# A change to a kernel

A Trainium2 kernel in Tile for eight cores. Each change is traced through the code before it is run; then its result is given, and at the end why.

## The inputs

From the reference program:

~~~python
kernel_name = 'mk_xattn_ffn_d1_seqx_r8_136057'
~~~

The reference program's inputs, by name, type and shape, before any split over the cores:

~~~text
x: bfloat16 [16, 128, 256]
ctx_1024: bfloat16 [16, 128, 128]
fside_BxSx2_0: bfloat16 [16, 128, 2]
L0_xattn_Wq: bfloat16 [256, 256]
L0_xattn_Wkv: bfloat16 [128, 512]
L0_xattn_Wout: bfloat16 [256, 256]
L0_xattn_bout: bfloat16 [256]
L0_ffn_W1: bfloat16 [1024, 256]
L0_ffn_b1: bfloat16 [1024]
L0_ffn_W2: bfloat16 [256, 1024]
L0_ffn_b2: bfloat16 [256]
L0_ffn_s_act1: bfloat16 [1]
L0_ffn_s_act2: bfloat16 [1]
~~~

## The kernel

This version passes the check below.

~~~python
import math
import concourse.bass as bass
from concourse import mybir
from concourse.libnrt import PhysicalAddress, get_dma_mask_from_physical, logical_to_physical_core_id
F32 = mybir.dt.float32
BF16 = mybir.dt.bfloat16
I32 = mybir.dt.int32
I16 = mybir.dt.int16
ALU = mybir.AluOpType
ACTF = mybir.ActivationFunctionType
AX = mybir.AxisListType
MAGIC = 1.5 * 2.0**23
NB = 2
CORES = ("core_a", "core_b", "hbm")
GROUPS = [list(range(8))]
SCALE = 1.0 / math.sqrt(8.0)
DEN_LO, DEN_HI = 1e-15, 1e15
def input_shard_spec():
    return {
        "x": (CORES, None, None),
        "ctx_1024": (CORES, None, None),
        "fside_BxSx2_0": (CORES, None, None),
        "L0_ffn_W1": (CORES, None),
        "L0_ffn_W2": (None, CORES),
    }
def kernel(tc, ins, outs):
    nc = tc.nc
    x, ctx, pos = ins["x"], ins["ctx_1024"], ins["fside_BxSx2_0"]
    Wq, Wkv, Wout, bout = (ins["L0_xattn_" + k] for k in ("Wq", "Wkv", "Wout", "bout"))
    W1, b1, W2, b2 = (ins["L0_ffn_" + k] for k in ("W1", "b1", "W2", "b2"))
    s1, s2 = ins["L0_ffn_s_act1"], ins["L0_ffn_s_act2"]
    out = outs[0]
    v, act, pool, pe = nc.vector, nc.scalar, nc.gpsimd, nc.tensor
    with (
        tc.tile_pool(name="sb", bufs=1) as sb,
        tc.tile_pool(name="work", bufs=2) as wk,
        tc.tile_pool(name="psl", bufs=1, space=bass.MemoryType.PSUM) as psl,
        tc.tile_pool(name="psm", bufs=1, space=bass.MemoryType.PSUM) as psm,
    ):
        def T(shape, dt, name):
            return sb.tile(shape, dt, name=name)
        lgn = [0]
        def lg_tile(shape, dt, name):
            lgn[0] += 1
            return psl.tile(shape, dt, name=f"{name}_{lgn[0]}", offset=4096 * (lgn[0] % 2))
        def mm_ps(shape, dt, name, bank="M"):
            if bank == "lg":
                return lg_tile(shape, dt, name)
            return psm.tile(shape, dt, name=name, tag="bank" + bank)
        x_sb = T([128, NB, 256], BF16, "x_sb")
        ctx_sb = T([128, NB, 128], BF16, "ctx_sb")
        pos_sb = T([128, NB, 2], BF16, "pos_sb")
        wq_sb = T([128, 2, 256], BF16, "wq_sb")
        wkv_sb = T([128, 512], BF16, "wkv_sb")
        wo_sb = T([128, 2, 256], BF16, "wo_sb")
        w12 = T([128, 2, 256], BF16, "w12")
        b1_sb = T([8, 128], BF16, "b1_sb")
        b2_sb = T([128, 256], BF16, "b2_sb")
        bo_sb = T([128, 256], BF16, "bo_sb")
        ss = T([128, 2], BF16, "ss")
        ident = T([128, 128], BF16, "ident")
        m16 = T([128, 4, 4], BF16, "m16")
        m4 = T([128, 4], BF16, "m4")
        mask = T([128, 4, 128], BF16, "mask")
        neg192 = T([128, 256], BF16, "neg192")
        neg128 = T([128, 128], BF16, "neg128")
        ones_row = T([2, 128], BF16, "ones_row")
        ones = T([128, 128], BF16, "ones")
        c3 = T([128, 256], BF16, "c3")
        c128 = T([128, 1], F32, "c128")
        c192 = T([128, 1], F32, "c192")
        magic = T([128, 2], F32, "magic")
        mhalf = T([128, 1], F32, "mhalf")
        s24 = T([24, 3, 8], BF16, "s24")
        s8 = T([24, 8], BF16, "s8")
        sel = T([24, 8, 128], BF16, "sel")
        vaug = T([128, NB, 32, 9], BF16, "vaug")
        avs, avt = {}, {}
        def av_bank(b, bank, bank3=None):
            n = 24 if bank3 else 32
            av = mm_ps([128, n, 9], F32, f"av{b}", bank)
            avs[b] = [av[:, 8 * i:8 * i + 8] for i in range(n // 8)]
            avt[b] = [(0, n, av)]
        def av_bank3(b, bank):
            av = mm_ps([128, 8, 9], F32, f"avl{b}", bank)
            avs[b].append(av)
            avt[b].append((24, 32, av))
        def av_of(b, lo, hi):
            for a, z, tl in avt[b]:
                if a <= lo and hi <= z:
                    return tl[:, lo - a:hi - a]
        def constants():
            v.memset(neg192[:], -192.0)
            v.memset(neg128[:], -128.0)
            pool.memset(ident[:], 1.0)
            pool.affine_select(out=ident[:], in_=ident[:], pattern=[[-1, 128]], base=0,
                               channel_multiplier=1, compare_op=ALU.is_equal, fill=0.0)
            v.memset(m16[:], 1.0)
            pool.affine_select(out=m16[:], in_=m16[:], pattern=[[-32, 4], [-8, 4]], base=0,
                               channel_multiplier=1, compare_op=ALU.is_ge, fill=0.0)
            pool.affine_select(out=m16[:], in_=m16[:], pattern=[[32, 4], [8, 4]], base=7,
                               channel_multiplier=-1, compare_op=ALU.is_ge, fill=0.0)
            v.memset(ones_row[:], 1.0)
            v.memset(c128[:], 128.0)
            v.memset(c192[:], 192.0)
            v.memset(magic[:, 0:1], MAGIC)
            v.memset(magic[:, 1:2], -MAGIC)
            v.memset(mhalf[:], -0.5)
            v.memset(vaug[:, :, :, 8:9], 1.0)
            v.memset(s24[:], 1.0)
            pool.affine_select(out=s24[:], in_=s24[:], pattern=[[-8, 3], [-1, 8]], base=0,
                               channel_multiplier=1, compare_op=ALU.is_equal, fill=0.0)
            v.tensor_reduce(out=m4[:], in_=m16[:].rearrange("p g j -> p j g"), axis=AX.X, op=ALU.max)
            pool.tensor_copy(mask[:], m4[:].unsqueeze(2).to_broadcast([128, 4, 128]))
            v.tensor_reduce(out=s8[:], in_=s24[:].rearrange("p i t -> p t i"), axis=AX.X, op=ALU.max)
        def dm(n, bank="M"):
            warm(n, mm_ps([128, 256], F32, "dm", bank)[:])
        def dmlg(n):
            warm(n, lg_tile([128, 256], F32, "dml")[:])
        def warm(n, dst):
            for _ in range(n):
                pe.matmul(dst, lhsT=neg128[:], rhs=neg192[:], start=True, stop=True)
        ang = T([128, NB, 2, 2, 2, 2], F32, "ang")
        angk = T([128, NB, 2, 8], F32, "angk")
        sck = T([128, NB, 2, 16, 8], BF16, "sck")
        scq = T([128, NB, 2, 16, 8], BF16, "scq")
        def angles():
            pos_bc = pos_sb[:].unsqueeze(3).to_broadcast([128, NB, 2, 2])
            for c in range(2):
                for f in range(2):
                    v.tensor_scalar(out=ang[:, :, c, :, f], in0=pos_bc, scalar1=(1.0, 0.01)[f] / (2 * math.pi),
                                    scalar2=(0.25, 0.0)[c], op0=ALU.mult, op1=ALU.add)
            angv = ang[:].rearrange("n b c p f s -> n b c (p f s)")
            v.tensor_scalar(out=angk[:], in0=angv, scalar1=MAGIC, scalar2=-MAGIC, op0=ALU.add, op1=ALU.add)
            v.tensor_tensor(out=angk[:], in0=angv, in1=angk[:], op=ALU.subtract)
            for b in range(NB):
                act.activation(sck[:, b], angk[:, b].unsqueeze(2).to_broadcast([128, 2, 16, 8]), ACTF.Sin, scale=2 * math.pi)
        def scale_tables(eng, b):
            eng.tensor_scalar(out=scq[:, b], in0=sck[:, b], scalar1=rstd[:, b:b + 1], scalar2=None, op0=ALU.mult)
        xn = T([128, NB, 256], BF16, "xn")
        mv = T([128, NB, 2], F32, "mv")
        rstd = T([128, NB], F32, "rstd")
        sts = T([128, NB, 6], F32, "sts")
        def ln1_aggr(b):
            v.bn_aggr(mv[:, b], sts[:, b])
        def ln1_rstd(b):
            v.tensor_scalar(out=rstd[:, b:b + 1], in0=mv[:, b, 1:2], scalar1=1e-5, scalar2=None, op0=ALU.add)
            pool.tensor_tensor(out=rstd[:, b:b + 1], in0=rstd[:, b:b + 1], in1=mhalf[:], op=ALU.pow)
        def ln1(b):
            ln1_aggr(b)
            ln1_rstd(b)
        def center(eng, b):
            eng.tensor_scalar(out=xn[:, b], in0=x_sb[:, b], scalar1=mv[:, b, 0:1], scalar2=None, op0=ALU.subtract)
        tabs = T([128, NB, 2, 2, 128], BF16, "tabs")
        xT = T([128, NB, 2, 128], BF16, "xT")
        cT = T([128, NB, 128], BF16, "cT")
        kblk = T([128, NB, 2, 4, 128], BF16, "kblk")
        qprod = T([128, NB, 2, 2, 128], BF16, "qprod")
        kprod = T([128, NB, 2, 2, 128], BF16, "kprod")
        kr = T([128, NB, 2, 128], BF16, "kr")
        wks = T([128, 256], BF16, "wks")
        wqs = T([128, 512], BF16, "wqs")
        wq_flat = wq_sb[:].rearrange("p k m -> p (k m)")
        def swap(eng, dst, src, s):
            d = dst.rearrange("p (m s) -> p m s", s=2)[:, :, s:s + 1]
            o = src.rearrange("p (m s) -> p m s", s=2)[:, :, 1 - s:2 - s]
            if s == 0:
                eng.tensor_scalar(out=d, in0=o, scalar1=-1.0, scalar2=None, op0=ALU.mult)
            else:
                eng.tensor_copy(d, o)
        def tables(b, which, bank="M"):
            tps = mm_ps([128, len(which), 2, 128], BF16, f"tabps{b}{which[0]}", bank)
            for n, i in enumerate(which):
                for c in range(2):
                    pe.transpose(tps[:, n, c], (scq, sck)[i][:, b, c].rearrange("n r d -> n (r d)"), ident[:])
            return tps
        def k_tables(bank):
            tps = mm_ps([128, NB, 2, 128], BF16, "ktabps", bank)
            for b in range(NB):
                for c in range(2):
                    pe.transpose(tps[:, b, c], sck[:, b, c].rearrange("n r d -> n (r d)"), ident[:])
            return tps
        def x_transpose(b, bank="M"):
            xtp = mm_ps([128, 2, 128], BF16, f"xtp{b}", bank)
            for k in range(2):
                pe.transpose(xtp[:, k], xn[:, b, k * 128:(k + 1) * 128], ident[:])
            return xtp
        def k_proj(ps, b, t):
            for s in range(2):
                pe.matmul(ps[:, s], lhsT=(wkv_sb, wks)[s][:, t * 128:(t + 1) * 128], rhs=cT[:, b], start=True, stop=True)
        def q_proj(ps, b, t):
            for s in range(2):
                for k in range(2):
                    w = wq_flat if s == 0 else wqs[:]
                    pe.matmul(ps[:, s], lhsT=w[:, k * 256 + t * 128:k * 256 + (t + 1) * 128], rhs=xT[:, b, k],
                              start=(k == 0), stop=(k == 1))
        def rot(dst, ps, b, i, t, tab=None):
            v.tensor_tensor(out=dst[:, b, t], in0=ps, in1=tabs[:, b, i] if tab is None else tab, op=ALU.mult)
        def rot2(dst, ps, b, i):
            v.tensor_tensor(out=dst[:, b], in0=ps, in1=tabs[:, b, i].unsqueeze(1).to_broadcast([128, 2, 2, 128]), op=ALU.mult)
        qr = T([128, NB, 2, 128], BF16, "qr")
        def q_add(b, t0, t1):
            v.tensor_tensor(out=qr[:, b, t0:t1], in0=qprod[:, b, t0:t1, 0], in1=qprod[:, b, t0:t1, 1], op=ALU.add)
        def k_add(b, t0, t1, eng=v):
            eng.tensor_tensor(out=kr[:, b, t0:t1], in0=kprod[:, b, t0:t1, 0], in1=kprod[:, b, t0:t1, 1], op=ALU.add)
        def k_mask(eng, b, t0, t1):
            n = t1 - t0
            eng.tensor_tensor(out=kblk[:, b, t0:t1], in0=kr[:, b, t0:t1].unsqueeze(2).to_broadcast([128, n, 4, 128]),
                              in1=mask[:].unsqueeze(1).to_broadcast([128, n, 4, 128]), op=ALU.mult)
        def v_proj(b, bank="M"):
            vps = mm_ps([128, 256], F32, f"vps{b}", bank)
            pe.matmul(vps[:], lhsT=cT[:, b], rhs=wkv_sb[:, 256:512], start=True, stop=True)
            return vps
        def v_copy(eng, b, vps):
            (eng.tensor_copy if eng is v else eng.copy)(vaug[:, b, :, 0:8], vps[:].rearrange("n (h e) -> n h e", e=8))
        mx = T([128, 2], BF16, "mx")
        mxall = T([128, 8, 2], BF16, "mxall")
        wpay = T([128, 512], BF16, "wpay")
        w1a = T([128, 8, 256], BF16, "w1a")
        w2a = T([128, 8, 256], BF16, "w2a")
        sf = T([128, 2], F32, "sf")
        rsf = T([128, 2], F32, "rsf")
        s1sq = T([128, 2], F32, "s1sq")
        sw = T([128, 2], F32, "sw")
        inv = T([128, 2], F32, "inv")
        sc = T([128, 2], F32, "sc")
        isc = T([128, 2], F32, "isc")
        cc = T([128, 1], F32, "cc")
        b2f = T([128, 256], F32, "b2f")
        b1i = T([128, 8], F32, "b1i")
        b1p = T([128, 3, 8], BF16, "b1p")
        b1T = T([24, 128], BF16, "b1T")
        def bcast(dst, src, stream):
            with tc.collective(replica_groups=GROUPS, shared_outs=[dst], sems=1, stream=stream) as c:
                (recv,) = c.sems
                c.remote_dma_broadcast_einops(dst, src, remote_sem=recv, repeat="R p f -> S p R f")
                c.wait_inc(recv, 16, acquire=[dst])
        def absmax():
            bcast(mxall[:], mx[:], "mx")
        def absmax_w(i):
            v.tensor_reduce(out=mx[:, i:i + 1], in_=w12[:, i], axis=AX.X, op=ALU.max, apply_absolute_value=True)
        def scales_pre():
            pool.tensor_copy(sf[:], ss[:])
            pool.memset(ones[:], 1.0 / 128.0)
            pool.memset(c3[:], 3.0 / 256.0)
            pool.tensor_tensor(out=s1sq[:, 0:1], in0=sf[:, 0:1], in1=sf[:, 0:1], op=ALU.mult)
            pool.tensor_scalar(out=s1sq[:, 1:2], in0=s1sq[:, 0:1], scalar1=1e-5, scalar2=None, op0=ALU.mult)
        def scales_pre2():
            v.reciprocal(rsf[:], sf[:])
        wi = T([128, 2, 256], BF16, "wi")
        mx2 = T([128, 2], BF16, "mx2")
        m1 = T([2, 1], F32, "m1")
        md = T([2, 2], BF16, "md")
        def scale_a(bank="X"):
            v.tensor_reduce(out=mx2[:], in_=mxall[:].rearrange("p r w -> p w r"), axis=AX.X, op=ALU.max)
            mt = mm_ps([2, 128], BF16, "mt", bank)
            pe.transpose(mt[:], mx2[:], ident[:])
            return mt
        def scale_m1(mt):
            v.tensor_reduce(out=m1[:], in_=mt[:], axis=AX.X, op=ALU.max)
        def scale_md():
            v.tensor_scalar(out=md[:], in0=ident[0:2, 0:2], scalar1=m1[:], scalar2=None, op0=ALU.mult)
        def scale_b2(bank="X"):
            mbc = mm_ps([128, 2], F32, "mbc", bank)
            pe.matmul(mbc[:], lhsT=ones_row[:], rhs=md[:], start=True, stop=True)
            return mbc
        def scale_c(mbc):
            v.tensor_scalar(out=sw[:], in0=mbc[:], scalar1=1.0 / 7.0, scalar2=None, op0=ALU.mult)
            v.reciprocal(inv[:], sw[:])
        def quant():
            for i in range(2):
                v.tensor_scalar(out=wi[:, i], in0=w12[:, i], scalar1=inv[:, i:i + 1], scalar2=192.0, op0=ALU.mult, op1=ALU.add)
        def w_transpose(bank="X"):
            wps = mm_ps([128, 4, 128], BF16, "wps", bank)
            for i in range(2):
                for k in range(2):
                    pe.transpose(wps[:, 2 * i + k], wi[:, i, k * 128:(k + 1) * 128], ident[:])
            return wps
        def send_w(wps):
            v.tensor_scalar(out=wpay[:], in0=wps[:].rearrange("p i f -> p (i f)"), scalar1=-192.0, scalar2=None, op0=ALU.add)
            with tc.collective(replica_groups=GROUPS, shared_outs=[w1a[:], w2a[:]], sems=2, stream="w") as c:
                r1, r2 = c.sems
                c.remote_dma_broadcast_einops(w1a[:], wpay[:, 0:256], remote_sem=r1, repeat="R p f -> S p R f")
                c.remote_dma_broadcast_einops(w2a[:], wpay[:, 256:512], remote_sem=r2, repeat="R p f -> S p R f")
                c.wait_inc(r1, 16, acquire=[w1a[:]])
                c.wait_inc(r2, 16, acquire=[w2a[:]])
        def scales_post():
            v.tensor_tensor(out=sc[:], in0=sf[:], in1=sw[:], op=ALU.mult)
            v.tensor_tensor(out=cc[:], in0=sc[:, 0:1], in1=rsf[:, 1:2], op=ALU.mult)
            v.reciprocal(isc[:], sc[:])
        def b1_tr(bank="M"):
            b1t = mm_ps([128, 8], BF16, "b1t", bank)
            pe.transpose(b1t[:], b1_sb[:], ident[0:8, 0:8])
            return b1t
        def b1_cp(b1t):
            v.tensor_copy(b1i[:], b1t[:])
        def b1_steps(eng):
            def int1():
                eng.tensor_scalar(out=b1i[:], in0=b1i[:], scalar1=isc[:, 0:1], scalar2=2.0**31, op0=ALU.mult, op1=ALU.min)
            def int2():
                eng.tensor_scalar(out=b1i[:], in0=b1i[:], scalar1=-(2.0**31), scalar2=MAGIC, op0=ALU.max, op1=ALU.add)
            def int3():
                eng.tensor_scalar(out=b1i[:], in0=b1i[:], scalar1=-MAGIC, scalar2=None, op0=ALU.add)
            def part(i):
                return lambda: eng.tensor_copy(b1p[:, i], b1i[:])
            def rest(i):
                return lambda: eng.tensor_tensor(out=b1i[:], in0=b1i[:], in1=b1p[:, i], op=ALU.subtract)
            return [int1, int2, int3, part(0), rest(0), part(1), rest(1), part(2)]
        def b1_rows_t(bank="M"):
            ps = mm_ps([24, 128], BF16, "b1Tp", bank)
            pe.transpose(ps[:], b1p[:].rearrange("p i t -> p (i t)"), ident[:])
            return ps
        def b1_rows_c(ps):
            act.copy(b1T[:], ps[:])
        def b2_a():
            v.tensor_scalar(out=b2f[:], in0=b2_sb[:], scalar1=isc[:, 1:2], scalar2=-(2.0**31), op0=ALU.mult, op1=ALU.max)
        def b2_b():
            v.tensor_scalar(out=b2f[:], in0=b2f[:], scalar1=2.0**31, scalar2=MAGIC, op0=ALU.min, op1=ALU.add)
        def b2_c():
            act.activation(b2f[:], b2f[:], ACTF.Identity, bias=magic[:, 1:2])
        every = [[T([128, 4, 256], BF16, f"every{b}{h}") for h in range(2)] for b in range(NB)]
        all8 = T([128, 8, 256], BF16, "all8")
        fl2 = T([128, 2], BF16, "fl2")
        flall = T([128, 8, 2], BF16, "flall")
        at = T([128, NB, 32, 8], BF16, "at")
        rden = T([128, NB, 32], F32, "rden")
        atT = T([128, NB, 2, 128], BF16, "atT")
        wTs = [T([128, 8, 128], BF16, f"wT{i}") for i in range(8)]
        def norm_r(b, lo, hi):
            v.reciprocal(rden[:, b, lo:hi], av_of(b, lo, hi)[:, :, 8])
        def norm_m(b, lo, hi):
            v.tensor_tensor(out=at[:, b, lo:hi], in0=av_of(b, lo, hi)[:, :, 0:8],
                            in1=rden[:, b, lo:hi].unsqueeze(2).to_broadcast([128, hi - lo, 8]), op=ALU.mult)
        def norm(b, lo, hi):
            norm_r(b, lo, hi)
            norm_m(b, lo, hi)
        def at_transpose(b, t, bank="M"):
            ps = mm_ps([128, 128], BF16, "atT_ps", bank)
            pe.transpose(ps[:], at[:, b, 16 * t:16 * t + 16].rearrange("p h e -> p (h e)"), ident[:])
            return ps
        def at_transpose2(b, bank="M"):
            ps = mm_ps([128, 2, 128], BF16, "atT2_ps", bank)
            for t in range(2):
                pe.transpose(ps[:, t], at[:, b, 16 * t:16 * t + 16].rearrange("p h e -> p (h e)"), ident[:])
            return ps
        def at_copy2(b, ps):
            v.tensor_copy(atT[:, b], ps[:])
        def at_copy(b, t, ps):
            v.tensor_copy(atT[:, b, t], ps[:])
        split_q = set()
        def logits(b, gg, nwarm=0):
            lg = lg_tile([128, 2, 4, 128], F32, "lg")
            warm(nwarm, lg[:, 0, 0:2])
            for j in range(4):
                for g2 in range(2):
                    g = gg * 2 + g2
                    t, r = g // 4, g % 4
                    terms = [qprod[32 * r:32 * r + 32, b, t, s] for s in range(2)] if (b, t) in split_q else [qr[32 * r:32 * r + 32, b, t]]
                    for n, rhs in enumerate(terms):
                        pe.matmul(lg[:, g2, j], lhsT=kblk[32 * r:32 * r + 32, b, t, j], rhs=rhs,
                                  start=(n == 0), stop=(n == len(terms) - 1))
            return lg
        def expw(b, gg, lg):
            act.activation(wTs[4 * b + gg][:], lg[:].rearrange("p a j q -> p (a j) q"), ACTF.Exp, scale=SCALE)
        def av_mm(b, gg):
            for h8 in range(8):
                h = gg * 8 + h8
                pe.matmul(avs[b][gg][:, h8], lhsT=wTs[4 * b + gg][:, h8], rhs=vaug[:, b, h], start=True, stop=True)
        def attn_safe(b):
            av_bank(b, "P")
            for g in range(8):
                t, r = g // 4, g % 4
                lg = lg_tile([128, 4, 128], F32, "lgs")
                terms = [qprod[32 * r:32 * r + 32, b, t, s] for s in range(2)] if (b, t) in split_q else [qr[32 * r:32 * r + 32, b, t]]
                for n, lhsT in enumerate(terms):
                    pe.matmul(lg[:], lhsT=lhsT, rhs=kblk[32 * r:32 * r + 32, b, t], start=(n == 0), stop=(n == len(terms) - 1))
                mrow = wk.tile([128, 4], F32, name="mrow")
                v.tensor_reduce(out=mrow[:], in_=lg[:], axis=AX.X, op=ALU.max)
                ls = wk.tile([128, 4, 128], F32, name="ls")
                v.tensor_tensor(out=ls[:], in0=lg[:], in1=mrow[:].unsqueeze(2).to_broadcast([128, 4, 128]), op=ALU.subtract)
                wr = wk.tile([128, 4, 128], BF16, name="wr")
                act.activation(wr[:], ls[:], ACTF.Exp, scale=SCALE)
                wtp = mm_ps([128, 4, 128], BF16, "wtp")
                for j in range(4):
                    pe.transpose(wtp[:, j], wr[:, j], ident[:])
                wT = wk.tile([128, 4, 128], BF16, name="wTs")
                v.tensor_copy(wT[:], wtp[:])
                for j in range(4):
                    h = g * 4 + j
                    pe.matmul(av_of(b, h, h + 1)[:, 0], lhsT=wT[:, j], rhs=vaug[:, b, h], start=True, stop=True)
            norm(b, 0, 32)
            for t in range(2):
                at_copy(b, t, at_transpose(b, t))
        class S:
            pass
        def new_q():
            q = S()
            q.hq = {}
            return q
        def flag(b, q=None):
            q = q or new_q()
            rc = wk.tile([128, 32], F32, name="rc")
            pool.tensor_scalar(out=rc[:], in0=rden[:, b], scalar1=1.0 / DEN_HI, scalar2=1.0 / DEN_LO, op0=ALU.max, op1=ALU.min)
            pool.tensor_tensor(out=rc[:], in0=rc[:], in1=rden[:, b], op=ALU.subtract)
            q.rc = rc
            return q
        def flag2(q, b):
            v.tensor_reduce(out=fl2[:, b:b + 1], in_=q.rc[:], axis=AX.X, op=ALU.max, apply_absolute_value=True)
        def out_proj_pre(q, b, bank="X"):
            q.x2p = mm_ps([128, 256], F32, f"x2p{b}", bank)[:]
            pe.matmul(q.x2p, lhsT=ident[:], rhs=x_sb[:, b], start=True, stop=False)
            pe.matmul(q.x2p, lhsT=ones[:], rhs=bo_sb[:], start=False, stop=False)
        def out_proj_a(q, b):
            pe.matmul(q.x2p, lhsT=atT[:, b, 0], rhs=wo_sb[:, 0], start=False, stop=False)
        def out_proj_b(q, b):
            pe.matmul(q.x2p, lhsT=atT[:, b, 1], rhs=wo_sb[:, 1], start=False, stop=True)
        def ln2_st(q):
            q.st = wk.tile([128, 6], F32, name="st")
            v.bn_stats(q.st[:], q.x2p)
        def ln2_ag(q):
            q.mv2 = wk.tile([128, 2], F32, name="mv2")
            v.bn_aggr(q.mv2[:], q.st[:])
        def ln2_stats(q, b):
            ln2_st(q)
            ln2_ag(q)
        def ln2_rs_pool_a(q):
            q.rs = wk.tile([128, 1], F32, name="rs")
            v.tensor_scalar(out=q.rs[:], in0=q.mv2[:, 1:2], scalar1=s1sq[:, 0:1], scalar2=s1sq[:, 1:2], op0=ALU.mult, op1=ALU.add)
        def ln2_rs_pool_b(q):
            pool.tensor_tensor(out=q.rs[:], in0=q.rs[:], in1=mhalf[:], op=ALU.pow)
        def ln2_rs(q):
            mv2 = q.mv2
            rs = q.rs = wk.tile([128, 1], F32, name="rs")
            act.activation(rs[:], mv2[:, 1:2], ACTF.Ln, scale=s1sq[:, 0:1], bias=s1sq[:, 1:2])
            act.activation(rs[:], rs[:], ACTF.Exp, scale=-0.5)
        def ln2_center(q):
            q.xc = wk.tile([128, 256], F32, name="xc")
            v.tensor_scalar(out=q.xc[:], in0=q.x2p, scalar1=q.mv2[:, 0:1], scalar2=None, op0=ALU.subtract)
        def ln2_quant(q):
            q.xq = wk.tile([128, 256], BF16, name="xq")
            v.tensor_scalar(out=q.xq[:], in0=q.xc[:], scalar1=q.rs[:], scalar2=192.0, op0=ALU.mult, op1=ALU.add)
        def resid(q):
            q.x2b = wk.tile([128, 256], F32, name="x2b")
            v.scalar_tensor_tensor(out=q.x2b[:], in0=b2f[:], scalar=sc[:, 1:2], in1=q.x2p, op0=ALU.mult, op1=ALU.add)
        hpn = [0]
        def hp_bias(q):
            q.hp = []
            for hh in range(2):
                hp = psl.tile([128, 4, 128], F32, name=f"hp{hpn[0]}", offset=(2048, 6144, 4096, 0)[hpn[0] % 4])
                hpn[0] += 1
                pe.matmul(hp[:], lhsT=b1T[:], rhs=sel[:, 4 * hh:4 * hh + 4], start=True, stop=False)
                q.hp.append(hp)
        def xq_transpose(q, bank="M"):
            ps = mm_ps([128, 2, 128], F32, "xqT_ps", bank)
            pe.matmul(ps[:], lhsT=neg128[:], rhs=c3[:], start=True, stop=False)
            for k in range(2):
                pe.matmul(ps[:, k], lhsT=q.xq[:, k * 128:(k + 1) * 128], rhs=ident[:], start=False, stop=(k == 1))
            q.xqps = ps
        def xq_clip(q):
            q.xqT = wk.tile([128, 2, 128], BF16, name="xqT")
            v.tensor_scalar(out=q.xqT[:], in0=q.xqps[:], scalar1=-8.0, scalar2=7.0, op0=ALU.max, op1=ALU.min)
        def ffn1(q, hh):
            for t4 in range(4):
                for k in range(2):
                    pe.matmul(q.hp[hh][:, t4], lhsT=w1a[:, 4 * hh + t4, k * 128:(k + 1) * 128], rhs=q.xqT[:, k], start=False,
                              stop=(t4 == 3 and k == 1))
        def evac(q, t0, t1, eng):
            hp = q.hp[t0 // 4][:, t0 % 4:t0 % 4 + t1 - t0]
            hq = q.hq[t0] = wk.tile([128, t1 - t0, 128], I16, name=f"hq{t0}{t1}")
            if eng is act:
                act.activation(hq[:], hp, ACTF.Relu, scale=cc[:])
            else:
                v.tensor_scalar(out=hq[:], in0=hp, scalar1=cc[:], scalar2=0.0, op0=ALU.mult, op1=ALU.max)
        def clip(q, t0, lo, hi):
            if not hasattr(q, "hc"):
                q.hc = wk.tile([128, 8, 128], BF16, name="hc")
            v.tensor_scalar(out=q.hc[:, lo:hi], in0=q.hq[t0][:, lo - t0:hi - t0], scalar1=15.0, scalar2=None, op0=ALU.min)
        def ffn2_start(q, bank="Q"):
            q.op = mm_ps([128, 256], F32, "op", bank)
        def ffn2(q, ts, first=False, last=False):
            for n, t in enumerate(ts):
                pe.matmul(q.op[:], lhsT=q.hc[:, t], rhs=w2a[:, t], start=(first and n == 0), stop=(last and n == len(ts) - 1))
        def mine(q):
            q.mine = wk.tile([128, 256], BF16, name="mine")
            v.scalar_tensor_tensor(out=q.mine[:], in0=q.op[:], scalar=sc[:, 1:2], in1=q.x2b[:], op0=ALU.mult, op1=ALU.add)
        def store(b, lo, src):
            n = src.shape[1]
            nc.sync.dma_start(out=out.rearrange("(r b) n d -> n r b d", b=NB)[:, lo:lo + n, b], in_=src)
        final = {}
        def open_final():
            final["cm"] = tc.collective(replica_groups=GROUPS, shared_outs=[flall[:]] + [e[:] for eb in every for e in eb], sems=5, stream="fin")
            final["c"] = final["cm"].__enter__()
        def close_final():
            final["cm"].__exit__(None, None, None)
        def send_flags():
            c = final["c"]
            c.remote_dma_broadcast_einops(flall[:], fl2[:], remote_sem=c.sems[4], repeat="R p f -> S p R f")
            c.wait_inc(c.sems[4], 16, acquire=[flall[:]])
        def send(qs):
            c = final["c"]
            for arm in tc.SwitchCoreId([mybir.EngineType.Pool, mybir.EngineType.SP]):
                base = arm.logical - arm.logical % 8
                phys = [logical_to_physical_core_id(base + r, arm.node_id_4) for r in range(8)]
                masks = [get_dma_mask_from_physical(p, phys[0]) for p in phys]
                me = arm.logical % 8
                pa = PhysicalAddress.from_phys(phys[0], node_id=arm.node_id_4)
                for b, q in enumerate(qs):
                    if me != 0:
                        c.remote_dma(every[b][me // 4][:, me % 4], q.mine[:], remote_sem=c.sems[2 * b + me // 4],
                                     pid=pa.pnc, routing_id=pa.rid, dma_engine_mask=masks[me])
                        continue
                    store(b, 0, q.mine[:].unsqueeze(1))
                    for h in range(2):
                        lo = 1 - h
                        c.wait_inc(c.sems[2 * b + h], sum(bin(m).count("1") for m in masks[4 * h + lo:4 * h + 4]),
                                   acquire=[every[b][h][:]])
                        store(b, 4 * h + lo, every[b][h][:, lo:4])
        def finish(b):
            q = new_q()
            out_proj_pre(q, b)
            out_proj_a(q, b)
            out_proj_b(q, b)
            ln2_stats(q, b)
            ln2_center(q)
            ln2_rs(q)
            resid(q)
            ln2_quant(q)
            hp_bias(q)
            xq_transpose(q)
            xq_clip(q)
            for hh in range(2):
                ffn1(q, hh)
            for hh in range(2):
                evac(q, 4 * hh, 4 * hh + 4, act)
                clip(q, 4 * hh, 4 * hh, 4 * hh + 4)
            ffn2_start(q)
            ffn2(q, range(8), True, True)
            mine(q)
            bcast(all8[:], q.mine[:], f"b{b}")
            store(b, 0, all8[:])
        fl = T([128, 8], BF16, "fl")
        fb = T([128, 1], BF16, "fb")
        fi = T([1, 1], I32, "fi")
        def flags_or():
            v.tensor_tensor(out=fl[:], in0=flall[:, :, 0], in1=flall[:, :, 1], op=ALU.max)
            v.tensor_scalar(out=fl[:], in0=fl[:], scalar1=0.0, scalar2=None, op0=ALU.not_equal)
            v.tensor_reduce(out=fb[:], in_=fl[:], axis=AX.X, op=ALU.max)
        def flags_t(bank="M"):
            ftp = mm_ps([1, 128], BF16, "ftp", bank)
            pe.transpose(ftp[:], fb[:], ident[:])
            return ftp
        def flags_i(ftp):
            v.tensor_reduce(out=fi[:], in_=ftp[:], axis=AX.X, op=ALU.max)
        with tc.manual_schedule():
            nc.sync.dma_start(out=pos_sb[:], in_=pos.rearrange("b n d -> n b d"))
            nc.sync.dma_start(out=x_sb[:], in_=x.rearrange("b n d -> n b d"))
            nc.sync.dma_start(out=ctx_sb[:], in_=ctx.rearrange("b n d -> n b d"))
            nc.sync.dma_start(out=wkv_sb[:], in_=Wkv[:, :])
            nc.sync.dma_start(out=wq_sb[:], in_=Wq.rearrange("(k p) m -> p k m", p=128))
            nc.sync.dma_start(out=w12[:, 0], in_=W1[:, :])
            nc.sync.dma_start(out=w12[:, 1].rearrange("p (r f) -> p r f", r=2), in_=W2.rearrange("(r p) f -> p r f", p=128))
            nc.sync.dma_start(out=ss[:, 0:1], in_=s1[:].partition_broadcast(128))
            nc.sync.dma_start(out=ss[:, 1:2], in_=s2[:].partition_broadcast(128))
            nc.sync.dma_start(out=wo_sb[:], in_=Wout.rearrange("(k p) m -> p k m", p=128))
            nc.sync.dma_start(out=bo_sb[:], in_=bout[:].partition_broadcast(128))
            nc.sync.dma_start(out=b1_sb[:], in_=b1[:].rearrange("(t p) -> t p", t=8))
            nc.sync.dma_start(out=b2_sb[:], in_=b2[:].partition_broadcast(128))
            constants()
            w0 = lg_tile([128, 256], F32, "w0")
            warm(11, w0[:])
            angles()
            v.bn_stats(sts[:, 0], x_sb[:, 0])
            ln1(0)
            center(v, 0)
            ctp = mm_ps([128, NB, 128], BF16, "ctp")
            for b in range(NB):
                pe.transpose(ctp[:, b], ctx_sb[:, b], ident[:])
            act.copy(cT[:], ctp[:])
            tk = k_tables("X")
            act.copy(tabs[:, :, 1], tk[:])
            swap(v, wks[:], wkv_sb[:, 0:256], 0)
            swap(v, wks[:], wkv_sb[:, 0:256], 1)
            xtp = x_transpose(0, "P")
            act.copy(xT[:, 0], xtp[:])
            act.preload_act_table_set("natural_log_exp_and_others")
            swap(v, wqs[:], wq_flat, 0)
            swap(pool, wqs[:], wq_flat, 1)
            k0a = mm_ps([128, 2, 128], F32, "k0a", "Q")
            k_proj(k0a, 0, 0)
            scale_tables(v, 0)
            warm(1, w0[:])
            tq0 = tables(0, [0])
            absmax_w(0)
            q0a = lg_tile([128, 2, 128], F32, "q0a")
            q_proj(q0a, 0, 0)
            k0b = mm_ps([128, 2, 128], F32, "k0b", "X")
            k_proj(k0b, 0, 1)
            q0b = mm_ps([128, 2, 128], F32, "q0b", "P")
            q_proj(q0b, 0, 1)
            rot(kprod, k0a[:], 0, 1, 0)
            v.tensor_copy(tabs[:, 0, 0], tq0[:, 0])
            k_add(0, 0, 1)
            rot(qprod, q0a[:], 0, 0, 0)
            vps = v_proj(0, "Q")
            q_add(0, 0, 1)
            k_mask(v, 0, 0, 1)
            raw = {}
            for nm, ps in (("k0b", k0b), ("q0b", q0b)):
                raw[nm] = T([128, 2, 128], BF16, "raw_" + nm)
                act.copy(raw[nm][:], ps[:])
            v_copy(act, 0, vps)
            scales_pre()
            v.bn_stats(sts[:, 1], x_sb[:, 1])
            pool.tensor_copy(sel[:], s8[:].unsqueeze(2).to_broadcast([24, 8, 128]))
            lg0 = logits(0, 0, 3)
            expw(0, 0, lg0)
            b1t = b1_tr()
            k1a = mm_ps([128, 2, 128], F32, "k1a", "X")
            k_proj(k1a, 1, 0)
            rot(kprod, raw["k0b"][:], 0, 1, 1)
            ln1_aggr(1)
            rot(qprod, raw["q0b"][:], 0, 0, 1)
            ln1_rstd(1)
            k_add(0, 1, 2)
            center(v, 1)
            q_add(0, 1, 2)
            b1_cp(b1t)
            k_mask(v, 0, 1, 2)
            rot(kprod, k1a[:], 1, 1, 0)
            lg1 = logits(0, 1)
            expw(0, 1, lg1)
            k1b = mm_ps([128, 2, 128], F32, "k1b", "P")
            k_proj(k1b, 1, 1)
            xtp = x_transpose(1)
            dm(3, "Q")
            v.tensor_copy(xT[:, 1], xtp[:])
            k_add(1, 0, 1, pool)
            scale_tables(v, 1)
            lg2 = logits(0, 2)
            expw(0, 2, lg2)
            q1 = [mm_ps([128, 2, 128], F32, f"q1{t}", "QX"[t]) for t in range(2)]
            q_proj(q1[0], 1, 0)
            tq1 = tables(1, [0])
            absmax_w(1)
            absmax()
            rot(kprod, k1b[:], 1, 1, 1)
            v.tensor_copy(tabs[:, 1, 0], tq1[:, 0])
            k_mask(v, 1, 0, 1)
            k_add(1, 1, 2)
            k_mask(pool, 1, 1, 2)
            rot(qprod, q1[0][:], 1, 0, 0)
            lg3 = logits(0, 3)
            expw(0, 3, lg3)
            q_proj(q1[1], 1, 1)
            scales_pre2()
            q_add(1, 0, 1)
            av_bank(0, "P")
            av_mm(0, 0)
            av_mm(0, 1)
            av_mm(0, 2)
            vps = v_proj(1, "M")
            lg4 = logits(1, 0)
            expw(1, 0, lg4)
            rot(qprod, q1[1][:], 1, 0, 1)
            av_mm(0, 3)
            mt = scale_a()
            lg5 = logits(1, 1)
            expw(1, 1, lg5)
            dm(3, "Q")
            v_copy(v, 1, vps)
            scale_m1(mt)
            q_add(1, 1, 2)
            scale_md()
            q0 = new_q()
            q1_ = new_q()
            mbc = scale_b2()
            norm_r(0, 0, 32)
            lg6 = logits(1, 2)
            expw(1, 2, lg6)
            norm_m(0, 0, 32)
            scale_c(mbc)
            out_proj_pre(q0, 0, "M")
            a0 = at_transpose2(0, "P")
            quant()
            at_copy2(0, a0)
            lg7 = logits(1, 3)
            expw(1, 3, lg7)
            av_bank(1, "Q", "M")
            av_mm(1, 0)
            av_mm(1, 1)
            wps = w_transpose("X")
            av_mm(1, 2)
            out_proj_a(q0, 0)
            out_proj_b(q0, 0)
            scales_post()
            b1s = b1_steps(pool)
            for f in b1s[:2]:
                f()
            send_w(wps)
            dm(2, "P")
            ln2_st(q0)
            norm_r(1, 0, 24)
            av_bank3(1, "lg")
            av_mm(1, 3)
            norm_r(1, 24, 32)
            norm_m(1, 0, 24)
            norm_m(1, 24, 32)
            out_proj_pre(q1_, 1, "X")
            dm(2, "P")
            ln2_ag(q0)
            ln2_rs(q0)
            for f in b1s[2:]:
                f()
            open_final()
            a0 = at_transpose2(1, "lg")
            b1t = b1_rows_t("Q")
            dm(2, "P")
            at_copy2(1, a0)
            b1_rows_c(b1t)
            ln2_center(q0)
            out_proj_a(q1_, 1)
            out_proj_b(q1_, 1)
            ln2_quant(q0)
            ln2_st(q1_)
            dm(1, "P")
            xq_transpose(q0, "P")
            hp_bias(q0)
            ln2_ag(q1_)
            ln2_rs(q1_)
            xq_clip(q0)
            ln2_center(q1_)
            flag(0, q0)
            flag(1, q1_)
            ffn1(q0, 0)
            ln2_quant(q1_)
            b2_a()
            b2_b()
            xq_transpose(q1_, "Q")
            ffn1(q0, 1)
            evac(q0, 0, 4, act)
            xq_clip(q1_)
            hp_bias(q1_)
            clip(q0, 0, 0, 4)
            evac(q0, 4, 8, act)
            b2_c()
            flag2(q0, 0)
            flag2(q1_, 1)
            send_flags()
            ffn1(q1_, 0)
            clip(q0, 4, 4, 8)
            ffn1(q1_, 1)
            resid(q0)
            evac(q1_, 0, 4, act)
            ffn2_start(q0, "P")
            ffn2(q0, range(0, 8), True, True)
            clip(q1_, 0, 0, 4)
            evac(q1_, 4, 8, act)
            flags_or()
            clip(q1_, 4, 4, 8)
            mine(q0)
            resid(q1_)
            ffn2_start(q1_, "Q")
            ffn2(q1_, range(0, 8), True, True)
            ftp = flags_t()
            mine(q1_)
            flags_i(ftp)
            send([q0, q1_])
            close_final()
        rv = nc.values_load(fi[:], min_val=0, max_val=1)
        with tc.If(rv > 0):
            for b in range(NB):
                attn_safe(b)
                finish(b)
~~~

## The check

Each version is built for the chip and then run in the instruction-level simulator with its race detector on. The run must end, and the outputs must be finite and agree with the reference within bounds. A version can fail by a data race, a semaphore race, a deadlock, NaN or inf, wrong values, a read of memory that it has not written, or a refusal by the build. The simulator fills memory that was never written with NaN and refuses most reads of bytes that still belong to an earlier tile. Tile gives a tile its slot at its first write; tiles of one tag take their slots in the order in which the code first writes them, while other ready work may be reordered; a deadlock over slots is found when the kernel is built. The race detector takes semaphore waits and drains, with what follows from them, as order. Queue order serves between TensorE's matmuls and transposes, except in the row-tile case below; on another engine it does not order a compute instruction's write after an earlier compute instruction's read, whatever the distance. It also counts as data races, when nothing orders them, two engines on one PSUM bank and 32-partition quadrant, reads included; two matmuls from different row tiles of one tiling mode into one bank and quadrant; and two Pool instructions in which different Q7 cores both read or both write the same 16 partitions, the cores being counted from each operand's start partition. A wait on an engine's compute instruction covers its earlier compute instructions. Most reads of SBUF or PSUM bytes last written under another tensor's name are refused, padding included.

## Change 1, to the kernel above

~~~diff
--- before.py
+++ after.py
@@ -226,8 +226,9 @@
         sc = T([128, 2], F32, "sc")
         isc = T([128, 2], F32, "isc")
         cc = T([128, 1], F32, "cc")
-        b2f = T([128, 256], F32, "b2f")
-        b1i = T([128, 8], F32, "b1i")
+        b2i = T([128, 256], I32, "b2i")
+        b1f = T([128, 8], F32, "b1f")
+        b1i = T([128, 8], I32, "b1i")
         b1p = T([128, 3, 8], BF16, "b1p")
         b1T = T([24, 128], BF16, "b1T")
         def bcast(dst, src, stream):
@@ -267,6 +268,7 @@
         def scale_c(mbc):
             v.tensor_scalar(out=sw[:], in0=mbc[:], scalar1=1.0 / 7.0, scalar2=None, op0=ALU.mult)
             v.reciprocal(inv[:], sw[:])
+            scales_sc()
         def quant():
             for i in range(2):
                 v.tensor_scalar(out=wi[:, i], in0=w12[:, i], scalar1=inv[:, i:i + 1], scalar2=192.0, op0=ALU.mult, op1=ALU.add)
@@ -284,40 +286,33 @@
                 c.remote_dma_broadcast_einops(w2a[:], wpay[:, 256:512], remote_sem=r2, repeat="R p f -> S p R f")
                 c.wait_inc(r1, 16, acquire=[w1a[:]])
                 c.wait_inc(r2, 16, acquire=[w2a[:]])
-        def scales_post():
+        def scales_sc():
             v.tensor_tensor(out=sc[:], in0=sf[:], in1=sw[:], op=ALU.mult)
+        def scales_isc():
+            v.reciprocal(isc[:], sc[:])
             v.tensor_tensor(out=cc[:], in0=sc[:, 0:1], in1=rsf[:, 1:2], op=ALU.mult)
-            v.reciprocal(isc[:], sc[:])
         def b1_tr(bank="M"):
             b1t = mm_ps([128, 8], BF16, "b1t", bank)
             pe.transpose(b1t[:], b1_sb[:], ident[0:8, 0:8])
             return b1t
         def b1_cp(b1t):
-            v.tensor_copy(b1i[:], b1t[:])
+            v.tensor_copy(b1f[:], b1t[:])
         def b1_steps(eng):
-            def int1():
-                eng.tensor_scalar(out=b1i[:], in0=b1i[:], scalar1=isc[:, 0:1], scalar2=2.0**31, op0=ALU.mult, op1=ALU.min)
-            def int2():
-                eng.tensor_scalar(out=b1i[:], in0=b1i[:], scalar1=-(2.0**31), scalar2=MAGIC, op0=ALU.max, op1=ALU.add)
-            def int3():
-                eng.tensor_scalar(out=b1i[:], in0=b1i[:], scalar1=-MAGIC, scalar2=None, op0=ALU.add)
+            def to_int():
+                eng.tensor_scalar(out=b1i[:], in0=b1f[:], scalar1=isc[:, 0:1], scalar2=None, op0=ALU.mult)
             def part(i):
                 return lambda: eng.tensor_copy(b1p[:, i], b1i[:])
             def rest(i):
                 return lambda: eng.tensor_tensor(out=b1i[:], in0=b1i[:], in1=b1p[:, i], op=ALU.subtract)
-            return [int1, int2, int3, part(0), rest(0), part(1), rest(1), part(2)]
+            return [to_int, part(0), rest(0), part(1), rest(1), part(2)]
         def b1_rows_t(bank="M"):
             ps = mm_ps([24, 128], BF16, "b1Tp", bank)
             pe.transpose(ps[:], b1p[:].rearrange("p i t -> p (i t)"), ident[:])
             return ps
         def b1_rows_c(ps):
             act.copy(b1T[:], ps[:])
-        def b2_a():
-            v.tensor_scalar(out=b2f[:], in0=b2_sb[:], scalar1=isc[:, 1:2], scalar2=-(2.0**31), op0=ALU.mult, op1=ALU.max)
-        def b2_b():
-            v.tensor_scalar(out=b2f[:], in0=b2f[:], scalar1=2.0**31, scalar2=MAGIC, op0=ALU.min, op1=ALU.add)
-        def b2_c():
-            act.activation(b2f[:], b2f[:], ACTF.Identity, bias=magic[:, 1:2])
+        def b2_int(eng):
+            eng.tensor_scalar(out=b2i[:], in0=b2_sb[:], scalar1=isc[:, 1:2], scalar2=None, op0=ALU.mult)
         every = [[T([128, 4, 256], BF16, f"every{b}{h}") for h in range(2)] for b in range(NB)]
         all8 = T([128, 8, 256], BF16, "all8")
         fl2 = T([128, 2], BF16, "fl2")
@@ -441,7 +436,7 @@
             v.tensor_scalar(out=q.xq[:], in0=q.xc[:], scalar1=q.rs[:], scalar2=192.0, op0=ALU.mult, op1=ALU.add)
         def resid(q):
             q.x2b = wk.tile([128, 256], F32, name="x2b")
-            v.scalar_tensor_tensor(out=q.x2b[:], in0=b2f[:], scalar=sc[:, 1:2], in1=q.x2p, op0=ALU.mult, op1=ALU.add)
+            v.scalar_tensor_tensor(out=q.x2b[:], in0=b2i[:], scalar=sc[:, 1:2], in1=q.x2p, op0=ALU.mult, op1=ALU.add)
         hpn = [0]
         def hp_bias(q):
             q.hp = []
@@ -682,7 +677,11 @@
             out_proj_pre(q0, 0, "M")
             a0 = at_transpose2(0, "P")
             quant()
+            scales_isc()
             at_copy2(0, a0)
+            b1s = b1_steps(pool)
+            for f in b1s[:3]:
+                f()
             lg7 = logits(1, 3)
             expw(1, 3, lg7)
             av_bank(1, "Q", "M")
@@ -692,10 +691,7 @@
             av_mm(1, 2)
             out_proj_a(q0, 0)
             out_proj_b(q0, 0)
-            scales_post()
-            b1s = b1_steps(pool)
-            for f in b1s[:2]:
-                f()
+            b2_int(v)
             send_w(wps)
             dm(2, "P")
             ln2_st(q0)
@@ -709,56 +705,53 @@
             dm(2, "P")
             ln2_ag(q0)
             ln2_rs(q0)
-            for f in b1s[2:]:
+            for f in b1s[3:]:
                 f()
             open_final()
             a0 = at_transpose2(1, "lg")
-            b1t = b1_rows_t("Q")
-            dm(2, "P")
+            dm(3, "P")
             at_copy2(1, a0)
-            b1_rows_c(b1t)
             ln2_center(q0)
             out_proj_a(q1_, 1)
             out_proj_b(q1_, 1)
+            b1t = b1_rows_t("Q")
+            b1_rows_c(b1t)
             ln2_quant(q0)
             ln2_st(q1_)
             dm(1, "P")
+            hp_bias(q0)
             xq_transpose(q0, "P")
-            hp_bias(q0)
             ln2_ag(q1_)
             ln2_rs(q1_)
             xq_clip(q0)
             ln2_center(q1_)
+            hp_bias(q1_)
             flag(0, q0)
             flag(1, q1_)
             ffn1(q0, 0)
             ln2_quant(q1_)
-            b2_a()
-            b2_b()
+            resid(q0)
             xq_transpose(q1_, "Q")
             ffn1(q0, 1)
             evac(q0, 0, 4, act)
             xq_clip(q1_)
-            hp_bias(q1_)
             clip(q0, 0, 0, 4)
             evac(q0, 4, 8, act)
-            b2_c()
+            resid(q1_)
             flag2(q0, 0)
             flag2(q1_, 1)
             send_flags()
             ffn1(q1_, 0)
             clip(q0, 4, 4, 8)
             ffn1(q1_, 1)
-            resid(q0)
             evac(q1_, 0, 4, act)
             ffn2_start(q0, "P")
             ffn2(q0, range(0, 8), True, True)
+            flags_or()
             clip(q1_, 0, 0, 4)
             evac(q1_, 4, 8, act)
-            flags_or()
             clip(q1_, 4, 4, 8)
             mine(q0)
-            resid(q1_)
             ffn2_start(q1_, "Q")
             ffn2(q1_, range(0, 8), True, True)
             ftp = flags_t()
~~~

### Trace

1. Hunks, in order.
   - Tiles: `b2f` F32 becomes `b2i` I32 [128,256]. `b1f` F32 [128,8] is added, and `b1i` becomes I32.
   - `scale_c` now ends by calling `scales_sc()`, which writes `sc`.
   - `scales_post` is split: `scales_isc` writes `isc`, then `cc`.
   - `b1_cp` writes `b1f`. `b1_steps` has six steps in place of eight.
   - `b2_a/b/c` become the single `b2_int`.
   - `resid` reads `b2i`.
   - Schedule: `scales_isc` follows `quant`, and three b1 steps run before `lg7`. `b2_int(v)` stands before `send_w`, and `b1s[3:]` comes after `ln2_rs(q0)`.
   - `dm(2,"P")` becomes `dm(3,"P")`. `b1_rows_t("Q")`/`b1_rows_c` move after `out_proj_b(q1_)`.
   - `hp_bias(q0)` goes ahead of `xq_transpose(q0,"P")`, and `hp_bias(q1_)` ahead of `ffn1(q0,0)`.
   - Both `resid` calls and `flags_or` move earlier.

2. Names. Does `scale_c` call something not yet defined? `scales_sc` is a later `def` in the same function, but `scale_c(mbc)` is called only in the schedule, after every `def`. `scales_post`, `b2_a`, `b2_b`, `b2_c` and `b2f` have no remaining caller: the schedule calls are removed, and `finish` reaches the bias only through `resid`, which now names `b2i`. `magic` is still written and no longer read, so no bad read can come of it.

3. Writers before readers.
   - `sc` reads `sf`, from `pool.tensor_copy(sf[:], ss[:])` in `scales_pre`, and `sw`, written two lines above.
   - `cc` reads `rsf`, from `scales_pre2()`, which comes before `av_bank(0, "P")`.
   - `isc` reads `sc`.
   - `b1f` is written whole by `b1_cp(b1t)`, before `k_mask(v, 0, 1, 2)`, and read by `to_int`, issued after `scales_isc`.
   - `b2i` is written whole by `b2_int(v)`, well before the first `resid(q0)`.
   - `evac` reads `cc` much later.
   All are tile accesses, so the dependencies are tracked and given semaphores, the DVE-to-Pool one on `isc` included.

4. b1 list. Steps are [to_int, part0, rest0, part1, rest1, part2]. `b1s[:3]` runs to_int, part0, rest0; `b1s[3:]` runs part1, rest1, part2. All three columns of `b1p` are written before `b1_rows_t`. The `rest` steps update `b1i` in place on Pool at the same start partition 0, over 8 partition-aligned core shares, so no two Q7 cores meet in one set of partitions.

5. Does the integer form change values? `to_int` writes F32 products into I32. With round to nearest, an integer N below 2^24 results. part0 = bf16(N); rest0 = N − part0, exact in fp32 and an integer, so I32 holds it. Take N = 70001: bf16 spacing there is 512, part0 = 70144, rest0 = −143, part1 = −143, rest1 = 0. The sum is exact. The mixed I32/BF16 subtract does not take the exact wrapping integer add of the Trainium skill's GPSIMD page, which needs one 32-bit integer dtype throughout; its ordinary path is fp32, and that suffices here.

6. Rounding and range. The removed lines rounded with MAGIC and clamped at ±2^31. The new cast has to round and saturate by itself; the Trainium skill does not state the cast's rounding mode. Were it truncation, each bias would be off by less than one step of `sc`, one unit of a quantised product; for b2 that is one activation step times max|W2|/7, small beside the residual. The kernel already leaves rounding to a cast in `evac` into I16. Saturation matters only for a quotient beyond 2^31, which would need an `sc` far smaller than ordinary weights and scales give. This is a residual risk.

7. Operand legality. `resid` takes `in0=b2i` (I32, SBUF) and `in1=q.x2p` (F32, PSUM): one PSUM tensor input, within the VectorE limit. `clip` already feeds I16 to DVE arithmetic, and `flags_i` already writes I32. Pool operands `b1f`, `isc`, `b1i`, `b1p` are all SBUF.

8. psl offsets for `hp_bias`. The lg counter runs: w0=1, q0a=2, lg0..lg7=3..10, avl1=11 (4096), `at_transpose2(1,"lg")`=12 (offset 0). The hp offsets are 2048 and 6144 for q0, then 4096 and 0 for q1_.
   - 2048 lies in lg7's span and 6144 in lg6's, both consumed by `expw`.
   - 4096 needs avl1 released: its readers `norm_r(1,24,32)` and `norm_m(1,24,32)` come earlier.
   - 0 needs the transpose released: `at_copy2(1, a0)` is earlier.
   The four hp tiles occupy four different 2 KiB banks, so `start=True` in one cannot clear bits of another. No lg tile is written afterwards before the `If`. Early allocation therefore waits on nothing later than itself.

9. Does moving the `b1_rows` pair create a cycle? PE: `out_proj_b(q1_)`, `b1_rows_t("Q")`, dm, `hp_bias(q0)`. The transpose needs `b1p` from Pool, whose steps precede `open_final`, and bank Q freed by `norm_m(1,0,24)`. `b1_rows_c` on ACT sits after `ln2_rs(q0)`, which needs only q0's statistics. First writes in Q stay av1, b1Tp, xqT of q1_, op; the next writer waits for `b1_rows_c`, issued before it. ACT then reaches `ln2_rs(q1_)`, needing DVE only. No cycle closes.

10. Bank P: dm(3), dm(1), xqT of q0, then op of q0. `xq_clip(q0)` frees it before `ffn2_start(q0,"P")`. Bank M keeps q0's x2p until `resid(q0)`, now earlier; `ftp` in M comes later. Bank X keeps q1_'s x2p until `resid(q1_)`. `x2b` takes two `work` slots, one for each q, and `mine` reads both.

11. Does `flags_or` ahead of q1_'s clips hang across cores? DVE waits there for `flall`. Each core's flags need `flag2` for both q, all before `send_flags()` in every core, and none of that needs another core's later DVE work. The wait therefore ends, merely earlier in the DVE stream.

12. Races on moved reads. `b2i` has one writer, and `b1i` is touched only by Pool. `resid` reads x2p after the closing `out_proj_b`, with no later PE write in that bank until release. No second engine enters those banks meanwhile.

13. Weighing: no ordering, slot or initialisation fault appears. The riskiest new access is the I32 `b1i`/`b2i` path with its casts; step 5's exact decomposition closes the arithmetic. The residue is an unstated cast rule or a type check on the Pool mix. The forecast is a pass.

Verdict before the run: it passes the check (chance of passing: 84 in 100).

### Result

The version was refused by the build.

~~~text
AssertionError: tensor_tensor on nc.gpsimd: an integer subtract needs in0, in1 and out of one dtype, got dt.int32, dt.bfloat16 and dt.int32 (neuron-cc: NCC_EBIR028 "Integer TensorTensor operation subtract requires matching dtypes for all operands"); convert first, or use nc.vector.tensor_tensor
~~~

## Trying a fix

The build refuses a Pool `tensor_tensor` subtract whose in0, in1 and out are int32, bfloat16 and int32. That is `rest(i)` in `b1_steps(pool)`: the change made `b1i` I32, while `b1p[:, i]` stayed BF16. Before it `b1i` was F32, so the subtract was not an integer one. In the failing order `to_int` and `part(0)` come first and `rest(0)` next; `rest(1)` has the same slip. A repair has to give the subtract no integer operand while the cast to I32 still does the rounding. Copying `b1i` back into the F32 tile `b1f`, whose biases `to_int` has then consumed, and taking the parts and rests there does so. A BF16 `b1p` must stay for the transpose, and Pool keeps the work. `resid` mixes types on VectorE, outside this rule.

~~~diff
--- before.py
+++ after.py
@@ -301,9 +301,11 @@
             def to_int():
                 eng.tensor_scalar(out=b1i[:], in0=b1f[:], scalar1=isc[:, 0:1], scalar2=None, op0=ALU.mult)
+            def to_float():
+                eng.tensor_copy(b1f[:], b1i[:])
             def part(i):
-                return lambda: eng.tensor_copy(b1p[:, i], b1i[:])
+                return lambda: eng.tensor_copy(b1p[:, i], b1f[:])
             def rest(i):
-                return lambda: eng.tensor_tensor(out=b1i[:], in0=b1i[:], in1=b1p[:, i], op=ALU.subtract)
-            return [to_int, part(0), rest(0), part(1), rest(1), part(2)]
+                return lambda: eng.tensor_tensor(out=b1f[:], in0=b1f[:], in1=b1p[:, i], op=ALU.subtract)
+            return [to_int, to_float, part(0), rest(0), part(1), rest(1), part(2)]
         def b1_rows_t(bank="M"):
             ps = mm_ps([24, 128], BF16, "b1Tp", bank)
~~~

Both subtracts become F32 minus BF16 into F32, the mix that the passing kernel had on Pool. The list grows to seven steps, and `b1s[:3]` with `b1s[3:]` still runs each once, all before `b1_rows_t`. No tile is added, and Tile orders the rewrite of `b1f` after its read. The new int32 copy resembles the `part(0)` copy that stood ahead of the refused line. What remains is a fault the refusal hid, in the moved PSUM work or the `b2i` types. Chance of passing: 85 in 100.

The patched version passed the check.

The run confirms that the patched lines build and pass; the patched version was not run on a chip. The patch cures the fault for the check and keeps the casts to I32. It gives up one step of the early group: `b1s[:3]` now ends at `part(0)`, so `rest(0)` follows `ln2_rs(q0)`. "A repair has to give the subtract no integer operand" is too strong: the message also offers "or use nc.vector.tensor_tensor".

## Why change 1 failed

The deciding rule comes from the build's message: on Pool an integer `tensor_tensor` subtract takes one dtype for both inputs and the output. Before the change the F32 `b1i` protected these lines, since a float subtract may take a bfloat16 operand. Float32 holds integers below 2^24 exactly, so the split into three parts stays sound on `b1f`.

On a chip. The build refuses this version, so no program exists and nothing reaches a chip.

The trace in hindsight. Step 5 went wrong. It saw "The mixed I32/BF16 subtract", noted that it misses the exact path, and concluded that "its ordinary path is fp32, and that suffices here". That settled the arithmetic and took for granted that the build accepts the instruction. The dtypes of `b1i` and `b1p`, with `b1_steps(pool)`, were all printed and showed the mismatch.

Step 7 then checked Pool's operands only for memory: "are all SBUF". Its dtype evidence, `clip` and `flags_i`, concerns other instructions on Vector.

Step 13 named "a type check on the Pool mix" as residue yet still forecast a pass. Its other worry, the cast's rounding, stays in the patched version through `to_int` and `b2_int`, and the outputs met the bounds there.

To carry over. When a change turns a tile from float to integer, list each `tensor_tensor` on Pool that touches it and compare the dtypes of `in0`, `in1` and `out`. An integer subtract there must have one dtype throughout, or the build refuses it.
